# A change to a kernel

A Trainium2 kernel in Tile. Each change is traced through the code before it is run; then its result is given, and at the end why.

## The inputs

From the reference program:

~~~python
kernel_name = 'mk_flamingo_gated_d2_seqx_r4_040c79'
~~~

The reference program's inputs, by name, type and shape:

~~~text
x: float32 [2, 1024, 256]
ctx_768: float32 [2, 154, 192]
g_xattn: float32 [2]
g_ffn: float32 [2]
L0_xattn_Wq: float32 [256, 1024]
L0_xattn_Wk: float32 [192, 1024]
L0_xattn_Wv: float32 [192, 1024]
L0_xattn_Wo: float32 [1024, 256]
L0_xattn_bo: float32 [256]
L0_ffn_W1: float32 [8, 256, 1024]
L0_ffn_b1: float32 [8, 1024]
L0_ffn_W2: float32 [8, 512, 256]
L0_ffn_b2: float32 [8, 256]
L0_ffn_Wr: float32 [256, 8]
L0_ffn_br: float32 [8]
L1_xattn_Wq: float32 [256, 1024]
L1_xattn_Wk: float32 [192, 1024]
L1_xattn_Wv: float32 [192, 1024]
L1_xattn_Wout: float32 [1024, 256]
L1_xattn_bout: float32 [256]
L1_ffn_cn_w1: float32 [256, 256]
L1_ffn_cn_b1: float32 [256]
L1_ffn_cn_w2: float32 [256, 128]
L1_ffn_cn_b2: float32 [128]
L1_ffn_cn_w3: float32 [128, 64]
L1_ffn_cn_b3: float32 [64]
L1_ffn_cn_w4: float32 [64, 1]
L1_ffn_cn_b4: float32 [1]
L1_ffn_gc_w1: float32 [256, 128]
L1_ffn_gc_b1: float32 [128]
L1_ffn_gc_w2: float32 [128, 64]
L1_ffn_gc_b2: float32 [64]
L1_ffn_gc_w3: float32 [64, 1]
L1_ffn_gc_b3: float32 [1]
L1_ffn_adaptive_range: float32 [1]
~~~

## The kernel

This version passes the check below. Parts that the changes do not touch are left out, as marked.

~~~python
import math
from contextlib import ExitStack
import numpy as np
import concourse.bacc as _bacc
import concourse.bass as bass
import concourse.tile as _tile
from concourse import mybir
from concourse._compat import with_exitstack
from concourse.bass_utils import run_bass_kernel_spmd
F32 = mybir.dt.float32
F16 = mybir.dt.float16
I32 = mybir.dt.int32
U32 = mybir.dt.uint32
AF = mybir.ActivationFunctionType
ALU = mybir.AluOpType
AX = mybir.AxisListType
PSUM = bass.MemoryType.PSUM
DRAM = bass.MemoryType.DRAM
P = 128
D = 256
NTOK = 2048
NT = NTOK // P
NB = 2
KEYS = 308
UNITS = 8
UPAD = 320
NCH = UNITS * UPAD // P
EPS = 1e-5
NE = 8
HID = 512
MT = 2 * NTOK // P + NE - 1
FGAP = 3
QTR = UNITS // 2
SX = 16.0
SW = 64.0
SP = 4096.0
SU = 64.0
class Ordered:
    def __init__(self, tc, engine):
        self.tc, self.engine = tc, engine
    def __getattr__(self, name):
        f = getattr(self.engine, name)
        def call(*a, **k):
            ins = f(*a, **k)
            self.tc.keep_in_program_order(ins)
            return ins
        return call
class Engines:
    def __init__(self, tc):
        nc = tc.nc
        self.vector = Ordered(tc, nc.vector)
        self.scalar = Ordered(tc, nc.scalar)
        self.gpsimd = Ordered(tc, nc.gpsimd)
        self.tensor = Ordered(tc, nc.tensor)
        self.sync = nc.sync
class Plan:
    def __init__(self):
        self.slots, self.now, self.count = {}, -6, 0
    def at(self, slot, rank, f, *a):
        assert slot >= self.now
        self.slots.setdefault(slot, []).append((rank, self.count, f, a))
        self.count += 1
    def run(self):
        while self.slots:
            todo = self.slots.get(self.now, [])
            while todo:
                todo.sort(key=lambda e: e[:2])
                rank, _, f, a = todo.pop(0)
                f(*a)
            self.slots.pop(self.now, None)
            self.now += 1
class Kern:
    def __init__(self, ctx, tc, ins, out):
        self.ctx, self.tc, self.ins, self.out = ctx, tc, ins, out
        self.nc = self.pinned = Engines(tc)
    def free_order(self, on):
        self.nc = self.tc.nc if on else self.pinned
    def split_steps(self, hi, lo, src, scale, act=True):
        nc = self.nc
        def high():
            if act:
                nc.scalar.activation(hi, src, AF.Copy, scale=scale)
            else:
                nc.vector.tensor_scalar_mul(hi, src, scale)
        def low():
            nc.vector.scalar_tensor_tensor(lo, src, scale, hi, ALU.mult, ALU.subtract)
        return high, low
    def split(self, *a, **k):
        for f in self.split_steps(*a, **k):
            f()
    def mm3(self, ps, a, b, first=True, last=True):
        mm = self.nc.tensor.matmul
        mm(ps, a[0], b[0], start=first, stop=False)
        mm(ps, a[0], b[1], start=False, stop=False)
        mm(ps, a[1], b[0], start=False, stop=last)
    def consts(self):
        nc, tc, ins = self.nc, self.tc, self.ins
        cp = self.cp
        g = cp.tile([P, 4], F32, name="gates")
        nc.sync.dma_start(g[:, 0:2], ins["g_xattn"].broadcast_to([P, 2]))
        nc.sync.dma_start(g[:, 2:4], ins["g_ffn"].broadcast_to([P, 2]))
        self.tg = cp.tile([P, 4], F32, name="tgates")
        nc.scalar.activation(self.tg, g, AF.Tanh)
        self.tgu = cp.tile([P, 2], F32, name="tgu")
        nc.vector.tensor_scalar_mul(self.tgu, self.tg[:, 0:2], SU / (SX * SW))
    def layernorm(self, pool, xt, hl, tag="ln", bufs=3):
        nc = self.nc
        st = pool.tile([P, 6], F32, name=f"{tag}_st", bufs=bufs)
        mv = pool.tile([P, 2], F32, name=f"{tag}_mv", bufs=bufs)
        rs = pool.tile([P, 1], F32, name=f"{tag}_rs", bufs=bufs)
        xn = pool.tile([P, D], F32, name=f"{tag}_xn", bufs=bufs)
        def moments():
            nc.vector.bn_stats(st, xt)
            nc.vector.bn_aggr(mv, st)
            nc.gpsimd.tensor_scalar(rs, mv[:, 1:2], EPS, 1.0 / (SX * SX), ALU.add, ALU.mult)
            nc.gpsimd.tensor_tensor(rs, rs, self.nhalf, ALU.pow)
        def scale():
            nc.vector.tensor_scalar(xn, xt, mv[:, 0:1], rs, ALU.subtract, ALU.mult)
        def high():
            nc.scalar.copy(hl[:, 0:D], xn)
        def low():
            nc.gpsimd.tensor_tensor(hl[:, D : 2 * D], xn, hl[:, 0:D], ALU.subtract)
        return moments, scale, high, low
    def load_ctx(self, wpool):
        nc, pool = self.nc, self.cp
        cT = self.ins["ctxT"]
        a = wpool.tile([P, KEYS], F32, name="ctx_a")
        b = wpool.tile([P, KEYS], F32, name="ctx_b")
# ... lines 129 to 131 left out
        self.c1 = [pool.tile([P, KEYS], F16, name=f"c1_{i}") for i in range(2)]
        self.c2 = [pool.tile([P, KEYS], F16, name=f"c2_{i}") for i in range(2)]
        def convert():
            self.split(self.c1[0], self.c1[1], a, SX)
            self.split(self.c2[0], self.c2[1], b, SX)
        return convert
    def ctx_weight(self, pool, w, pair, tag, bufs):
        nc = self.nc
        s = slice(pair * D, (pair + 1) * D)
        a = pool.tile([P, D], F32, name="cw_a", bufs=2)
        b = pool.tile([P, D], F32, name="cw_b", bufs=2)
        nc.sync.dma_start(a, w[0:P, s])
        nc.sync.dma_start(b[0:64], w[P:192, s])
        nc.sync.dma_start(b[64:128], w[P:192, s])
        hi, lo, st = (pool.tile([P, D], F16, name=f"{tag}_{n}", bufs=bufs) for n in ("hi", "lo", "st"))
        def convert():
            nc.scalar.activation(hi, a, AF.Copy, scale=SW)
            nc.scalar.activation(st, b, AF.Copy, scale=SW)
            nc.vector.scalar_tensor_tensor(lo, a, SW, hi, ALU.mult, ALU.subtract)
            nc.vector.scalar_tensor_tensor(st[64:128], b[64:128], SW, st[64:128], ALU.mult, ALU.subtract)
        return (hi, lo, st), convert
    def ctx_project(self, o, w, i, k):
        mm = self.nc.tensor.matmul
        hi, lo, st = w
        s = slice(i * P, (i + 1) * P)
        mm(o, hi[:, s], self.c1[0][:, k], start=True, stop=False)
        mm(o, hi[:, s], self.c1[1][:, k], start=False, stop=False)
        mm(o, lo[:, s], self.c1[0][:, k], start=False, stop=False)
        mm(o, st[:, s], self.c2[0][:, k], start=False, stop=False)
        mm(o, st[0:64, s], self.c2[1][0:64, k], start=False, stop=True)
    def pair_jobs(self, dst, w, alloc, batch=None):
        sc = SX / (SX * SW)
        hi, lo = dst
        n = KEYS // 2
        ps = {}
        def project(i):
            ps[i] = alloc()
            self.ctx_project(ps[i][:, :KEYS], w(), i, slice(0, KEYS))
        def place(i):
            self.split(hi[:, i, :KEYS], lo[:, i, :KEYS], ps[i][:, :KEYS], sc)
        def project_b():
            ps[0] = alloc().rearrange("p (i k) -> p i k", i=2)
            for i in range(2):
                self.ctx_project(ps[0][:, i, :n], w(), i, slice(batch * n, (batch + 1) * n))
        def place_b():
            for h in range(2):
                r, k = slice(h * 64, h * 64 + 64), slice(h * n, h * n + n)
                self.split(hi[r, :, k], lo[r, :, k], ps[0][r, :, :n], sc)
        if batch is not None:
            return [(project_b, place_b)]
        return [(lambda: project(0), lambda: place(0)), (lambda: project(1), lambda: place(1))]
    def wo_pair(self, layer, pair, wpool, name, bufs):
        nc = self.nc
        wo = wpool.tile([P, 2, D], F32, name="wqo", bufs=2)
        nc.sync.dma_start(
            wo, self.ins[f"L{layer}_Wo"][pair * D : (pair + 1) * D].rearrange("(u p) d -> p u d", p=P)
        )
        wos = [wpool.tile([P, 2, D], F16, name=f"{name}_{i}", bufs=bufs) for i in range(2)]
        return wos, lambda: self.split(wos[0], wos[1], wo, SW)
    def u_jobs(self, layer, U, VT, wos, pair, alloc):
        nc = self.nc
        tg = self.tgu[:, layer : layer + 1]
        c0 = pair * 5
        jobs = []
        for cc, n in ((0, 2), (2, 1), (3, 2)):
            ps = {}
            def product(cc=cc, n=n, ps=ps):
                ps[0] = alloc()
                for i in range(n):
                    o = ps[0][:, i * D : (i + 1) * D]
                    r0 = (cc + i) * P
                    for j in range(2):
                        lo, hi = max(r0, j * UPAD), min(r0 + P, (j + 1) * UPAD)
                        if lo >= hi:
                            continue
                        k = slice(lo - j * UPAD, hi - j * UPAD)
                        self.mm3(o[lo - r0 : hi - r0], [v[:, j, k] for v in VT], [w[:, j, :] for w in wos()])
            def keep(cc=cc, n=n, ps=ps):
                dst = [t[:, c0 + cc : c0 + cc + n, :].rearrange("p c d -> p (c d)") for t in U]
                src = ps[0][:, : n * D]
                nc.scalar.activation(dst[0], src, AF.Copy, scale=tg)
                nc.vector.scalar_tensor_tensor(dst[1], src, tg, dst[0], ALU.mult, ALU.subtract)
            jobs.append((product, keep))
        return jobs
    def wq_pair(self, layer, ws, pair, wpool):
        nc = self.nc
        s = slice(pair * D, (pair + 1) * D)
        w = wpool.tile([P, 2, D], F32, name="wqo", bufs=2)
        nc.sync.dma_start(w, self.ins[f"L{layer}_Wq"][:, s].rearrange("(k p) d -> p k d", p=P))
        return lambda: self.split(ws[0][:, :, s], ws[1][:, :, s], w, SW)
    def open_arena(self, pool):
        self.W1 = [pool.tile([P, NE, 2, 2 * HID], F16, name=f"arena{k}") for k in range(2)]
        a, b = (t.rearrange("p e i h -> p (e i h)") for t in self.W1)
        n = [0, 0]
        def view(f, i, shape):
            size = math.prod(shape)
            v = f[:, n[i] : n[i] + size]
            n[i] += size
            names = "abcd"[: len(shape)]
            return v.rearrange(f"p ({' '.join(names)}) -> p {' '.join(names)}", **dict(zip(names, shape)))
        self.q = [[view(a, 0, (UNITS, 2 * P)) for _ in range(2)] for _ in range(2)]
        self.xT = [view(a, 0, (4, 2 * P)) for _ in range(2)]
        self.wq0 = [view(a, 0, (2, 1024)) for _ in range(2)]
        self.Pb = [view(b, 1, (2, UNITS // 2, UPAD)) for _ in range(3)]
        self.PT = [view(b, 1, (2, NCH // 2, P)) for _ in range(3)]
    def attention(self, layer, KT, U, wq, bo, get_x, put_x, pools, plan, load_x):
        nc = self.nc
        nb = len(KT)
        G = 2 if layer == 0 else 1
        keys = KEYS // G
        c = (0.125 if layer == 0 else 1.5 * 128**-0.5) / (SX * SX)
        pool, xp, psp, pss, pso = pools
        nblk = 2
        xs, Es, sms, pos, pss_t, pss_q = {}, {}, {}, {}, {}, {}
        at = plan.at
        if not layer:
            self.nhalf = self.cp.tile([P, 1], F32, name="nhalf")
            nc.gpsimd.memset(self.nhalf, -0.5)
        for Pt in self.Pb:
            nc.gpsimd.memset(Pt.rearrange("p i u k -> p (i u) k")[:, :, KEYS:], 0.0)
        def prepare(t):
            blk, i = divmod(t, nblk)
            xT = self.xT[blk % 2]
            xt = xs[t] = get_x(t)
            hl = xp.tile([P, 2 * D], F16, name="xhl")
            steps = self.layernorm(xp, xt, hl)
            def turn():
                steps[3]()
                nc.sync.dma_start(xT[:, :, i * P : (i + 1) * P], hl, transpose=True)
                nc.gpsimd.tensor_tensor(xt, xt, bo, ALU.add)
            return (*steps[:3], turn)
        def project(blk, u0, n):
            xT, q = self.xT[blk % 2], self.q[blk % 2]
            ps = psp.tile([P, 512], F32, name="ps_q")
            for j in range(n):
                u = u0 + j
                for k in range(2):
                    self.mm3(
                        ps[:, j * D : (j + 1) * D],
                        [w[:, k, u * P : (u + 1) * P] for w in wq],
                        [xT[:, k, :], xT[:, 2 + k, :]],
                        first=k == 0,
                        last=k == 1,
                    )
            dst = [a[:, u0 : u0 + n, :].rearrange("p u t -> p (u t)") for a in q]
            return self.split_steps(dst[0], dst[1], ps[:, : n * D], SX / (SX * SW))
        def scores(t, g):
            b = t // (NT // NB) if nb == 2 else 0
            q = self.q[t // nblk % 2]
            ts = slice((t % nblk) * P, (t % nblk) * P + P)
            if g == 0:
                sms[t] = [pool.tile([P, UNITS * G], F32, name=n, bufs=3) for n in ("nm", "sm", "rc")]
            pss_t[t, g] = ps = pss.tile([P, 2, 512], F32, name="ps_s")
            for j in range(2):
                u = 2 * g + j
                self.mm3(ps[:, j, :KEYS], [a[:, u, ts] for a in q], [k[:, u, :] for k in KT[b]])
        def maxima(t, g):
            nm, ps = sms[t][0], pss_t[t, g]
            hs = slice(g * 2 * G, (g + 1) * 2 * G)
            nc.vector.tensor_reduce(
                nm[:, hs],
                ps[:, :, :KEYS].rearrange("p u (g k) -> p u g k", g=G),
                AX.X,
                ALU.max,
                negate=True,
            )
            nc.vector.tensor_scalar_mul(nm[:, hs], nm[:, hs], c)
        def exponent(t, g):
            nm, sm, rc = sms[t]
            ps = pss_t.pop((t, g))
            if g % 2 == 0:
                Es[t, g // 2] = pool.tile([P, UNITS // 2, KEYS], F32, name="E", bufs=3)
            E = Es[t, g // 2]
# ... lines 305 to 315 left out
        def normalize(t, h):
            nm, sm, rc = sms[t]
            hs = slice(4 * h * G, (4 * h + 4) * G)
            nc.vector.reciprocal(rc[:, hs], sm[:, hs])
            nc.vector.tensor_scalar_mul(rc[:, hs], rc[:, hs], SP)
            Ev = Es[t, h].rearrange("p u (g k) -> p (u g) k", g=G)
            nc.gpsimd.tensor_tensor(Ev, Ev, rc[:, hs].unsqueeze(2).broadcast_to([P, 4 * G, keys]), ALU.mult)
        def high(t, h):
            f = nc.vector.tensor_copy if h and layer == 0 else nc.scalar.copy
            f(self.Pb[(2 * t + h) % 3][:, 0, :, :KEYS], Es[t, h])
        def low(t, h):
            Pt = self.Pb[(2 * t + h) % 3]
            e = nc.gpsimd if h and layer == 0 else nc.vector
            e.tensor_tensor(Pt[:, 1, :, :KEYS], Es.pop((t, h)), Pt[:, 0, :, :KEYS], ALU.subtract)
        def turn_p(t, h):
            i = (2 * t + h) % 3
            nc.sync.dma_start(
                self.PT[i].rearrange("p i c k -> p (i c) k"),
                self.Pb[i].rearrange("p i u k -> p (i u k)"),
                transpose=True,
            )
        def weighted(t, g):
            b = t // (NT // NB) if nb == 2 else 0
            if g == 0:
                pos[t] = pso.tile([P, 512], F32, name="ps_o")
            po = pos[t]
            PT = self.PT[(2 * t + g // 2) % 3]
# ... lines 343 to 350 left out
            if g == 3:
                self.side = po[:, D:]
        def begin(t, slot):
            steps = prepare(t)
            steps[0]()
            at(slot + 3, 4, steps[1])
            at(slot + 4, 4, steps[2])
            at(slot + 6, 6, steps[3])
        def finish(t, slot):
            for d, rank, f in put_x(t, pos.pop(t)[:, :D], xs.pop(t)) or ():
                at(slot + d, rank, f)
        def start_q(blk, u, slot):
            hi, lo = project(blk, u, 1)
            at(slot + 1, 0.5, hi)
            at(slot + 1, 2.5, lo)
        def first_q(up):
            steps[up] = project(0, 2 * up, 2)
        def first_q_out(up):
            for f in steps.pop(up):
                f()
# ... lines 371 to 399 left out
        def prepare_pair(t):
            steps = [prepare(i) for i in (t, t + 1)]
            for f in zip(*steps):
                for g in f:
                    g()
        at(-5, 0, prepare_pair, 0)
        at(-1, 6, prepare_pair, 2)
    def gated_bias(self, name, gate, pool):
        nc = self.nc
        b = pool.tile([P, D], F32, name=f"gb_{name}")
        nc.sync.dma_start(b, self.ins[name].broadcast_to([P, D]))
        nc.vector.tensor_scalar_mul(b, b, self.tg[:, gate : gate + 1])
        return b
    def layer0_attention(self, x_in, x_out, xsd, wd, KT1, U1, right):
        nc, tc = self.nc, self.tc
        plan = Plan()
        with ExitStack() as es:
            pool = lambda n, b=1, s=es, **k: s.enter_context(tc.tile_pool(name=n, bufs=b, **k))
# ... lines 418 to 424 left out
            wk = pool("a0_work")
            stage = [ExitStack()]
            wp = pool("a0_w", s=stage[0])
            new_q = lambda: psp.tile([P, 512], F32, name="ps_q")
            new_o = lambda: pso.tile([P, 512], F32, name="ps_o")
            xin = {}
            def load_x(t):
                xin[t] = xp.tile([P, D], F32, name="xin", bufs=10)
                nc.sync.dma_start(xin[t], x_in[t * P : (t + 1) * P, :])
            def put_x(t, ps, xb):
                xo = xp.tile([P, D], F32, name="xo")
                nc.vector.scalar_tensor_tensor(xo, ps, 1.0 / (SP * SU), xb, ALU.mult, ALU.add)
                nc.sync.dma_start(x_out[t * P : (t + 1) * P, :], xo)
                return self.route_tile(t, xp, pso, xo, xsd)
            KT = [[p.tile([P, UNITS, KEYS], F16, name=f"KT{b}_{i}") for i in range(2)] for b, p in enumerate((k0, k1))]
            U = [[p.tile([P, NCH, D], F16, name=f"U{b}_{i}") for i in range(2)] for b, p in enumerate((k0, k1))]
            VT = [[wp.tile([P, 2, UPAD], F16, name=f"VT{b}_{i}") for i in range(2)] for b in range(2)]
            load_x(0)
            load_x(1)
            ctx_convert = self.load_ctx(wp)
            for t in (*KT[0], *VT[0], *VT[1]):
                nc.vector.memset(t, 0.0)
            at = plan.at
            W = {}
            def load_k(p):
                W["k", p] = self.ctx_weight(wp, self.ins["L0_Wk"], p, f"k{p}", 1)
                W["q", p] = self.wq_pair(0, self.wq0, p, wp)
            def convert_k(p):
                W["k", p][1]()
                W.pop(("q", p))()
            def load_v(p):
                W["v", p] = self.ctx_weight(wp, self.ins["L0_Wv"], p, f"v{p}", 1)
                W["o", p] = self.wo_pair(0, p, wp, f"wo{p}", 1)
            def convert_v(p):
                W["v", p][1]()
                W["o", p][1]()
            def k_job(p, b, alloc):
                return self.pair_jobs([t[:, 2 * p : 2 * p + 2] for t in KT[b]], lambda: W["k", p][0], alloc, b)[0]
            def v_job(p, b, alloc):
                return self.pair_jobs(VT[p % 2], lambda: W["v", p][0], alloc, b)[0]
            def u_jobs(p, b, alloc):
                return self.u_jobs(0, U[b], VT[p % 2], lambda: W["o", p][0], p, alloc)
            def vu_jobs(b, alloc):
                u = [u_jobs(p, b, alloc) for p in range(QTR)]
                v = [v_job(p, b, alloc) for p in range(QTR)]
                return [v[0], v[1], *u[0], v[2], *u[1], v[3], *u[2], *u[3]]
# ... lines 471 to 478 left out
            for p in range(QTR):
                product, keep = k_job(p, 0, new_q)
                at(p - 2 if p else -3, 3.3, product)
                if p < 3:
                    at(p - 1, 2.6, convert_k, p + 1)
                at(p - 1, 3.0, keep)
                if p > 1:
                    at(p - 4, 9, load_k, p)
                at(p - 1, 9.2, load_v, p)
                at(p, 4.5, convert_v, p)
            at(0, 9.5, self.moe_consts)
            n, last = 0, None
            for i, (product, keep) in enumerate(vu_jobs(0, new_o)):
                s = 2 + i * 7 // 16
                at(s, 3.5 + 0.02 * i, product)
                if last:
                    at(s, 3.51 + 0.02 * i, last)
                last = keep
            at(9, 2.6, last)
            late = vu_jobs(1, new_q) + [k_job(p, 1, new_q) for p in range(QTR)]
            for i, (product, keep) in enumerate(late):
                at(9 + i, 3.5, product)
                at(10 + i, 2.6, keep)
            early = 10 + len(late)
            def clear():
                for t in KT[1]:
                    nc.gpsimd.memset(t, 0.0)
            at(9, 9, clear)
            for t in range(4, 7):
                at(-2, 9, load_x, t)
            def next_stage():
                stage[0].close()
                stage[0] = ExitStack()
                stage[1:] = [pool("a0_stage", s=stage[0])]
            at(early, 9, next_stage)
            def weight_steps(src, dst, high, low):
                T = {}
                def load():
                    T["w"] = stage[1].tile(list(src.shape), F32, name="raw", bufs=4)
                    nc.scalar.dma_start(T["w"], src)
                    T["h"] = stage[1].tile([P, 2, *src.shape[1:]], F16, name="halves", bufs=3)
                def store():
                    nc.scalar.dma_start(dst, T["h"])
                at(max(high - 5, early), 9.5, load)
                at(high, 4, lambda: self.split_steps(T["h"][:, 0], T["h"][:, 1], T["w"], SW)[0]())
                at(low, 4, lambda: self.split_steps(T["h"][:, 0], T["h"][:, 1], T["w"], SW)[1]())
                at(low + 1, 3, store)
            slot = -(-early // 4) * 4
            for i in range(3 * NE):
                e, k = divmod(i, 2)
                if i < 2 * NE:
                    src = self.ins["L0_W1"][e, k * P : (k + 1) * P, :]
                else:
                    e, k = i - 2 * NE, 2
                    src = self.ins["L0_W2"][e].rearrange("(k p) d -> p k d", p=P)
                dst = wd[k, :, e]
                if k == 2:
                    dst = dst.rearrange("p i (k d) -> p i k d", d=D)
                weight_steps(src, dst, slot + 1 + i % 2, slot + 3 + i % 2)
                slot += 4 * (i % 2)
            def swap():
                kb.close()
                p = pool("k1", s=right, side="right")
                KT1[:] = [p.tile([P, UNITS, KEYS], F16, name=f"KT1_{i}") for i in range(2)]
                U1[:] = [p.tile([P, NCH, D], F16, name=f"U1_{i}") for i in range(2)]
            at(4 * (NT // NB - 1) + 8 + 3, 9, swap)
            at(slot + 1, 9, next_stage)
            VT1 = []
            def load_1(p):
                wp = stage[1]
                if p == 0:
                    VT1[:] = [wp.tile([P, 2, UPAD], F16, name=f"VT1_{i}") for i in range(2)]
                    for t in VT1:
                        nc.gpsimd.memset(t[:, :, KEYS:], 0.0)
                W["k", p] = self.ctx_weight(wp, self.ins["L1_Wk"], p, "k", 2)
                W["v", p] = self.ctx_weight(wp, self.ins["L1_Wv"], p, "v", 2)
                W["o", p] = self.wo_pair(1, p, wp, "wo", 2)
            def convert_1(p):
                W["k", p][1]()
                W["v", p][1]()
                W["o", p][1]()
            def jobs_1(p):
                jobs = self.pair_jobs([t[:, 2 * p : 2 * p + 2] for t in KT1], lambda: W["k", p][0], new_q)
                jobs += self.pair_jobs(VT1, lambda: W["v", p][0], new_q)
                jobs += self.u_jobs(1, U1, VT1, lambda: W["o", p][0], p, new_q)
                for product, keep in jobs:
                    product()
                    keep()
            for p in range(QTR):
                s = slot + 2 + 3 * p
                at(s, 9, load_1, p)
                at(s + 2, 4.5, convert_1, p)
                at(s + 3, 3.6, jobs_1, p)
            at(58, 3.6, self.route_half, 0, xp, new_q)
            self.attention(0, KT, U, self.wq0, bo, xin.pop, put_x, (wk, xp, psp, pss, pso), plan, load_x)
            def reload():
                nc.sync.dma_start(self.W1[0], wd[0])
            at(66, 9, reload)
            plan.run()
            stage[0].close()
    def layer1_attention(self, x1d, ysd, KT, U, wq, x3, o, sums):
        nc, tc = self.nc, self.tc
        plan = Plan()
        with ExitStack() as es:
            pool = lambda n, b=1, s=es, **k: s.enter_context(tc.tile_pool(name=n, bufs=b, **k))
# ... lines 584 to 591 left out
            def load_x(t):
                x1 = xp.tile([P, D], F32, name="x1", bufs=7)
                nc.sync.dma_start(x1, x1d[t * P : (t + 1) * P, :])
                xin[t] = [x1]
                for k in range(2):
                    y = xp.tile([P, D], F32, name=f"yg{k}", bufs=7)
                    c = k * NT + t
                    nc.gpsimd.indirect_dma_start(
                        y, None, ysd, bass.IndirectOffsetOnAxis(self.slot[:, c : c + 1], 0)
                    )
                    xin[t].append(y)
            def get_x(t):
                x, *ys = xin.pop(t)
                for k, y in enumerate(ys):
                    xn = x3[:, t, :] if k else xp.tile([P, D], F32, name="xc")
                    nc.vector.scalar_tensor_tensor(xn, y, self.gate[:, k, t : t + 1], x, ALU.mult, ALU.add)
                    x = xn
                return x
            def put_x(t, ps, xb):
                nc.vector.scalar_tensor_tensor(x3[:, t, :], ps, 1.0 / (SP * SU), xb, ALU.mult, ALU.add)
                return self.ffn_tile(t, xp, pso, x3[:, t, :], o, sums)
# ... lines 613 to 618 left out
    def moe_consts(self):
        nc, cp = self.nc, self.cp
        self.iota = cp.tile([P, P], F32, name="iota")
        nc.sync.dma_start(self.iota, self.ins["c_iota"])
        self.tok = cp.tile([P, NT], F32, name="tok")
        nc.sync.dma_start(self.tok, self.ins["c_tok"])
        self.tri = cp.tile([P, P], F16, name="tri")
        nc.sync.dma_start(self.tri, self.ins["c_tri"])
        self.tri8 = cp.tile([P, NE, NE], F32, name="tri8")
        nc.sync.dma_start(self.tri8, self.ins["c_tri8"])
        self.ones = cp.tile([P, P], F16, name="ones")
        nc.gpsimd.memset(self.ones, 1.0)
        self.br = cp.tile([P, NE], F32, name="br")
        nc.sync.dma_start(self.br, self.ins["L0_br"].broadcast_to([P, NE]))
        wr = cp.tile([P, 2, NE], F32, name="wr")
        nc.sync.dma_start(wr, self.ins["L0_Wr"].rearrange("(k p) e -> p k e", p=P))
        self.wr = [cp.tile([P, 2, NE], F16, name=f"wr{i}") for i in range(2)]
        self.split(self.wr[0], self.wr[1], wr, SW)
        self.logits = cp.tile([P, NT, NE], F32, name="logits")
        self.top = cp.tile([P, NT, NE], F32, name="top")
        self.topi = cp.tile([P, NT, NE], U32, name="topi")
    def side_ps(self, t, pso):
        return self.side if t + 3 < NT else pso.tile([P, 512], F32, name="ps_o")[:, D:]
    def route_tile(self, t, pool, pso, xt, xsd):
        nc = self.nc
        hl = pool.tile([P, 2 * D], F16, name="rhl")
        xT = pool.tile([P, 4, P], F16, name="rxT")
        steps = self.layernorm(pool, xt, hl, "rl", 2)
        ps_l = {}
        def turn():
            steps[3]()
            nc.sync.dma_start(xT, hl, transpose=True)
            nc.sync.dma_start(xsd[t * P : (t + 1) * P, :], hl)
        def logits():
            ps = ps_l[0] = self.side_ps(t, pso)
            n = 0
            for k in range(2):
                for i in range(2):
                    for j in range(2):
                        nc.tensor.matmul(
                            ps[:, :NE], xT[:, 2 * i + k, :], self.wr[j][:, k, :], start=n == 0, stop=n == 7
                        )
                        n += 1
        def largest():
            ps = ps_l[0]
            lg = self.logits[:, t, :]
            nc.vector.scalar_tensor_tensor(lg, ps[:, :NE], 1.0 / (SX * SW), self.br, ALU.mult, ALU.add)
            nc.vector.max(self.top[:, t, :], lg)
            nc.vector.max_index(self.topi[:, t, :], self.top[:, t, :], lg)
        return tuple(zip((1, 2, 3, 4, 11, 12), (4, 4, 4, 6, 3, 4), (*steps[:3], turn, logits, largest)))
    def route_half(self, b, pool, alloc):
        nc, cp = self.nc, self.cp
        V = nc.vector
        HT = NT // NB
        ts = slice(b * HT, (b + 1) * HT)
        if b == 0:
            self.oh = cp.tile([P, 2, NT, NE], F32, name="r_oh")
            self.M = cp.tile([P, NT, NE], F16, name="r_M")
            self.rank = cp.tile([P, 2, NT], F32, name="r_rank")
            self.rhi = cp.tile([P, 2, NT], F32, name="r_hi")
            self.rlo = cp.tile([P, 2, NT], F32, name="r_lo")
        oh, M = self.oh[:, :, ts, :], self.M[:, ts, :]
        idx = pool.tile([P, 2, HT], F32, name="r_idx")
# ... lines 682 to 690 left out
        ps = alloc()[:, : HT * NE]
        mm = nc.tensor.matmul
        flat = M.rearrange("p t e -> p (t e)")
        mm(ps, self.tri, flat, start=True, stop=False)
# ... lines 695 to 700 left out
        sel = pool.tile([P, 2, HT, NE], F32, name="r_sel")
        for k in range(2):
            V.tensor_tensor(sel[:, k], oh[:, k], ps.rearrange("p (t e) -> p t e", e=NE), ALU.mult)
        rank, hi, lo = (t[:, :, ts] for t in (self.rank, self.rhi, self.rlo))
        V.tensor_reduce(rank, sel, AX.X, ALU.add)
        ri = pool.tile([P, 2, HT], I32, name="r_i")
# ... lines 707 to 710 left out
    def route_rows(self, b, e):
        for k in range(2):
            for t in range(b * NT // NB, (b + 1) * NT // NB):
                e.tensor_scalar(
                    self.row[:, k, t, :],
                    self.iota,
                    self.rlo[:, k, t : t + 1],
                    self.tok[:, t : t + 1],
                    ALU.is_equal,
                    ALU.mult,
                )
    def route(self, pool, alloc):
        nc, cp = self.nc, self.cp
        V = nc.vector
        st = lambda n, shape, dt=F32: pool.tile(shape, dt, name=n)
# ... lines 726 to 740 left out
        tiles = st("r_tiles", [P, NE])
# ... lines 742 to 770 left out
        self.source = cp.tile([P, MT], I32, name="source")
# ... lines 772 to 782 left out
        self.expert = cp.tile([P, MT], I32, name="expert")
        V.tensor_copy(self.expert, ef)
        slot = st("r_slot", [P, 2 * NT])
        V.scalar_tensor_tensor(slot, tile, float(P), self.rlo.rearrange("p k t -> p (k t)"), ALU.mult, ALU.add)
        self.slot = cp.tile([P, 2 * NT], I32, name="slot")
# ... lines 788 to 794 left out
        self.gate = cp.tile([P, 2, NT], F32, name="gate")
# ... lines 796 to 798 left out
    def experts(self, pool, psh, psy, W2, xsd, ysd):
        nc = self.nc
        W1 = self.W1
        ET = mybir.EngineType
        why = "the expert index is clamped to 0..7 when it is made"
        def row(w, e, *rest):
            return w[(slice(None), bass.ds(e, 1), *rest)].rearrange("p o f -> p (o f)")
        live = {}
        def fetch(j):
            xg = pool.tile([P, 2 * D], F16, name="xg", bufs=3)
# ... lines 809 to 818 left out
            bias = pool.tile([P, 2 * HID + D], F32, name="bias", bufs=5)
            nc.sync.dma_start(bias, self.ins["L0_b"][bass.ds(e, 1), :].broadcast_to([P, 2 * HID + D]))
            live[j] = {"xg": xg, "b": bias}
        def turn(j):
            L = live[j]
            L["xT"] = pool.tile([P, 4, P], F16, name="xgT", bufs=3)
            nc.sync.dma_start(L["xT"], L["xg"], transpose=True)
        def hidden(j):
            L = live[j]
# ... lines 828 to 835 left out
            for half in range(2):
                ps = L[half] = psh.tile([P, HID], F32, name=f"ps_h{half}")
# ... lines 838 to 846 left out
        def gate(j):
            L = live[j]
            a = pool.tile([P, HID], F32, name="m_a", bufs=2)
            nc.vector.scalar_tensor_tensor(a, L["b"][:, :HID], SX * SW, L[0], ALU.mult, ALU.add)
            sl = pool.tile([P, HID], F32, name="m_s", bufs=2)
            nc.scalar.activation(sl, a, AF.Silu, scale=1.0 / (SX * SW))
            g = L["g"] = pool.tile([P, HID], F32, name="m_g", bufs=2)
            nc.vector.scalar_tensor_tensor(g, L["b"][:, HID : 2 * HID], SX * SW, L[1], ALU.mult, ALU.add)
            nc.gpsimd.tensor_tensor(g, g, sl, ALU.mult)
        def high(j):
            L = live[j]
            hl = L["hl"] = pool.tile([P, 2, HID], F16, name="m_hl", bufs=2)
            nc.scalar.activation(hl[:, 0], L["g"], AF.Copy, scale=SX / (SX * SW))
        def low(j):
            L = live[j]
            hl = L["hl"]
            nc.vector.scalar_tensor_tensor(hl[:, 1], L["g"], SX / (SX * SW), hl[:, 0], ALU.mult, ALU.subtract)
            L["aT"] = pool.tile([P, 8, P], F16, name="m_aT", bufs=2)
            nc.sync.dma_start(L["aT"], hl.rearrange("p i h -> p (i h)"), transpose=True)
        def output(j):
            L = live[j]
            ps = L["y"] = psy.tile([P, 512], F32, name="ps_y")
            for k in range(4):
                self.mm3(
                    ps[:, :D],
                    [L["aT"][:, k, :], L["aT"][:, 4 + k, :]],
                    [row(W2, L["e"], i, slice(k * D, (k + 1) * D)) for i in range(2)],
                    first=k == 0,
                    last=k == 3,
                )
        def store(j):
            L = live.pop(j)
            y = pool.tile([P, D], F32, name="m_y", bufs=3)
            nc.vector.scalar_tensor_tensor(y, L["b"][:, 2 * HID :], SX * SW, L["y"][:, :D], ALU.mult, ALU.add)
            nc.sync.dma_start(ysd[j * P : (j + 1) * P, :], y)
# ... lines 882 to 895 left out
    def ffn_consts(self, pool, wpool):
        nc, ins = self.tc.nc, self.ins
        self.cn = {}
        w = wpool.tile([P, 2, 256], F32, name="cnr_w1")
        nc.sync.dma_start(w, ins["cn_w1"].rearrange("(k p) m -> p k m", p=P))
        self.cn["w1"] = [pool.tile([P, 2, 256], F16, name=f"cn_w1_{i}") for i in range(2)]
        self.split(*self.cn["w1"], w, SW)
        for n, kt, m in (("w2", 2, 128), ("w3", 1, 64)):
            self.cn[n] = pool.tile([P, kt, m], F32, name=f"cn_{n}")
            nc.sync.dma_start(self.cn[n], ins[f"cn_{n}"].rearrange("(k p) m -> p k m", p=P))
        w = wpool.tile([64, 1], F32, name="cnr_w4")
        nc.sync.dma_start(w, ins["cn_w4"])
        self.cn["w4"] = pool.tile([64, P], F32, name="cn_w4")
        nc.vector.tensor_copy(self.cn["w4"], w.broadcast_to([64, P]))
        self.gc = {}
        for n, kt, m in (("w1", 2, 128), ("w2", 1, 64)):
            self.gc[n] = pool.tile([P, kt, m], F32, name=f"gc_{n}")
            nc.sync.dma_start(self.gc[n], ins[f"gc_{n}"].rearrange("(k p) m -> p k m", p=P))
        w = wpool.tile([64, 1], F32, name="gcr_w3")
        nc.sync.dma_start(w, ins["gc_w3"])
        self.gc["w3"] = pool.tile([64, P], F32, name="gc_w3")
        nc.vector.tensor_copy(self.gc["w3"], w.broadcast_to([64, P]))
        for d, pre, cols in ((self.cn, "cn", (("b1", 2), ("b2", 1), ("b3", 0))), (self.gc, "gc", (("b1", 1), ("b2", 0)))):
            for n, k in cols:
                r = P if k else 64
                d[n] = pool.tile([r, max(k, 1)], F32, name=f"{pre}_{n}")
                nc.sync.dma_start(d[n], ins[f"{pre}_{n}"].rearrange("(k p) o -> p (k o)", p=r))
        for d, n, src in ((self.cn, "b4", "cn_b4"), (self.gc, "b3", "gc_b3")):
            d[n] = pool.tile([P, 1], F32, name=src)
            nc.sync.dma_start(d[n], ins[src].broadcast_to([P, 1]))
            nc.vector.tensor_scalar_mul(d[n], d[n], 0.5)
        self.sgn = pool.tile([P, 1], F32, name="sgn")
        nc.sync.dma_start(self.sgn, ins["c_sgn"])
        ar = pool.tile([P, 1], F32, name="ar")
        nc.sync.dma_start(ar, ins["adaptive_range"].broadcast_to([P, 1]))
        self.sar = pool.tile([P, 1], F32, name="sar")
        nc.vector.tensor_tensor(self.sar, ar, self.sgn, ALU.mult)
        self.slope = pool.tile([P, 1], F32, name="slope")
        nc.vector.tensor_scalar_mul(self.slope, self.sar, 0.3)
        self.ident = pool.tile([P, P], F32, name="ident")
        nc.sync.dma_start(self.ident, ins["c_ident"])
    def global_net(self, pool, psp, sums, A):
        nc, gc = self.nc, self.gc
        tile = lambda n, c=1: pool.tile([P, c], F32, name=n)
        m, h1, h2, th = tile("gc_m", 2), tile("gc_h1"), tile("gc_h2"), tile("gc_th")
        def mean():
            nc.vector.tensor_reduce(m, sums, AX.X, ALU.add)
            nc.vector.tensor_scalar_mul(m, m, 2.0 / (NTOK * SX))
        def first():
            ps = psp.tile([P, 512], F32, name="ps_f")
            for k in range(2):
                nc.tensor.matmul(ps[:, :1], gc["w1"][:, k, :], m[:, k : k + 1], start=k == 0, stop=k == 1)
            nc.scalar.activation(h1, ps[:, :1], AF.Gelu, bias=gc["b1"])
        def second():
            ps = psp.tile([P, 512], F32, name="ps_f")
            nc.tensor.matmul(ps[:64, :1], gc["w2"][:, 0, :], h1, start=True, stop=True)
            nc.scalar.activation(h2[:64], ps[:64, :1], AF.Gelu, bias=gc["b2"])
        def third():
            ps = psp.tile([P, 512], F32, name="ps_f")
            nc.tensor.matmul(ps[:, :1], gc["w3"], h2[:64], start=True, stop=True)
            nc.scalar.activation(th, ps[:, :1], AF.Tanh, bias=gc["b3"], scale=0.5)
        def finish():
            nc.vector.tensor_scalar_mul(th, th, 0.7)
            nc.vector.tensor_tensor(A, th, self.sar, ALU.mult)
            nc.vector.scalar_tensor_tensor(A, self.sgn, 0.1, A, ALU.mult, ALU.add)
        return mean, first, second, third, finish
    def ffn_tile(self, t, pool, pso, xt, o, sums):
        nc = self.nc
        st = pool.tile([P, 6], F32, name="f_st", bufs=4)
        mv = pool.tile([P, 2], F32, name="f_mv", bufs=4)
        rs = pool.tile([P, 1], F32, name="f_rs", bufs=4)
        xn = pool.tile([P, D], F32, name="f_xn")
        ps_t = {}
        def moments():
            nc.vector.bn_stats(st, xt)
            nc.vector.bn_aggr(mv, st)
            nc.gpsimd.tensor_scalar(rs, mv[:, 1:2], EPS, 1.0 / (SX * SX), ALU.add, ALU.mult)
            nc.gpsimd.tensor_tensor(rs, rs, self.nhalf, ALU.pow)
        def scale():
            nc.vector.tensor_scalar(xn, xt, mv[:, 0:1], rs, ALU.subtract, ALU.mult)
        def turn():
            ps = ps_t[0] = self.side_ps(t, pso)
            for k in range(2):
                nc.tensor.transpose(ps[:, k * P : (k + 1) * P], xn[:, k * P : (k + 1) * P], self.ident)
        def keep():
            blk, i = divmod(t, 4)
            for k in range(2):
                nc.scalar.activation(
                    o[blk][k][:, i * P : (i + 1) * P],
                    ps_t[0][:, k * P : (k + 1) * P],
                    AF.Copy,
                    accum_out=sums[:, k, t : t + 1],
                )
        return (0, 3.6, moments), (8, 4, scale), (11, 3, turn), (12, 4, keep)
    def ffn_cycle(self, pool, psp, o, A):
        nc, cn = self.nc, self.cn
        sc = 1.0 / (SX * SW)
        s = {}
        tile16 = lambda n: pool.tile([P, 512], F16, name=n)
        tile32 = lambda n, **k: pool.tile([P, 512], F32, name=n, **k)
        V = nc.vector
        def o_high():
            s["o"] = [(tile16(f"f_oh{k}"), tile16(f"f_ol{k}")) for k in range(2)]
            nc.scalar.copy(s["o"][0][0], o[0])
            V.tensor_copy(s["o"][1][0], o[1])
        def o_low():
            for k in range(2):
                V.tensor_tensor(s["o"][k][1], o[k], s["o"][k][0], ALU.subtract)
        def l1():
            s["p1"] = []
            for m in range(2):
                ps = psp.tile([P, 512], F32, name="ps_f")
                for k, xk in enumerate(s["o"]):
                    self.mm3(
                        ps, [t[:, k, m * P : (m + 1) * P] for t in cn["w1"]], xk, first=k == 0, last=k == 1
                    )
                s["p1"].append(ps)
        def g1():
            s["h1"] = [tile32(f"f_a{m}") for m in range(2)]
            for m in range(2):
                nc.scalar.activation(s["h1"][m], s["p1"][m], AF.Gelu, bias=cn["b1"][:, m : m + 1], scale=sc)
        def l2():
            ps = s["p2"] = psp.tile([P, 512], F32, name="ps_f")
            for k in range(2):
                nc.tensor.matmul(ps, cn["w2"][:, k, :], s["h1"][k], start=k == 0, stop=k == 1)
        def g2():
            s["h2"] = tile32("f_b")
            nc.scalar.activation(s["h2"], s["p2"], AF.Gelu, bias=cn["b2"])
        def l3():
            ps = s["p3"] = psp.tile([P, 512], F32, name="ps_f")
            nc.tensor.matmul(ps[:64], cn["w3"][:, 0, :], s["h2"], start=True, stop=True)
        def g3():
            s["h3"] = tile32("f_c")
            nc.scalar.activation(s["h3"][:64], s["p3"][:64], AF.Gelu, bias=cn["b3"])
        def l4():
            ps = s["p4"] = psp.tile([P, 512], F32, name="ps_f")
            nc.tensor.matmul(ps, cn["w4"], s["h3"][:64], start=True, stop=True)
        def g4():
            s["th"] = tile32("f_th")
            nc.scalar.activation(s["th"], s["p4"], AF.Tanh, bias=cn["b4"], scale=0.5)
        def c0():
            s["cs"] = tile32("f_cs")
            V.tensor_scalar(s["cs"], s["th"], self.slope, A(), ALU.mult, ALU.add)
            s["d"] = [tile32(f"f_d{k}") for k in range(2)]
            for k in range(2):
                nc.gpsimd.tensor_tensor(s["d"][k], s["cs"], o[1 - k], ALU.mult)
        def c1():
            new = [tile32(f"f_o{k}", bufs=5) for k in range(2)]
            for k in range(2):
                V.tensor_tensor(new[k], o[k], s["d"][k], ALU.subtract if k else ALU.add)
            o[:] = new
        return o_high, o_low, l1, g1, l2, g2, l3, g3, l4, g4, c0, c1
    def ffn(self, pool, psp, o, sums, x3, out):
        nc = self.nc
        NBK = NTOK // 512
        A = {}
        gsteps = {}
        for b in range(NB):
            A[b] = pool.tile([P, 1], F32, name=f"gc_A{b}", bufs=1)
            gsteps[b] = self.global_net(pool, psp, sums[:, :, 8 * b : 8 * b + 8], A[b])
        g = pool.tile([P, 1], F32, name="f_g")
        nc.vector.tensor_scalar_mul(g, self.tg[:, 3:4], 1.0 / SX)
        def final(b, i):
            def f():
                ps = psp.tile([P, 512], F32, name="ps_f")
                for k in range(2):
                    nc.tensor.transpose(ps[:, k * P : (k + 1) * P], o[b][k][:, i * P : (i + 1) * P], self.ident)
                t = 4 * b + i
                y = pool.tile([P, D], F32, name="f_y", bufs=4)
                nc.vector.scalar_tensor_tensor(y, ps[:, :D], g, x3[:, t, :], ALU.mult, ALU.add)
                nc.sync.dma_start(out[t * P : (t + 1) * P, :], y)
            return f
# ... lines 1068 to 1075 left out
        live = {}
# ... lines 1077 to 1089 left out
def kernel_body(ctx, tc, ins, out):
    k = Kern(ctx, tc, ins, out)
    k.cp = ctx.enter_context(tc.tile_pool(name="const", bufs=1))
    dp = ctx.enter_context(tc.tile_pool(name="dram", bufs=1, space=DRAM))
    x1d = dp.tile([NTOK, D], F32, name="x1d")
    xsd = dp.tile([NTOK, 2 * D], F16, name="xsd")
    ysd = dp.tile([MT * P, D], F32, name="ysd")
    wd = dp.tile([3, P, NE, 2, 2 * HID], F16, name="wd")
    KT1, U1, wq1 = [], [], []
    right = ExitStack()
    with ExitStack() as es:
        pool = lambda n, b=1, s=es, **a: s.enter_context(tc.tile_pool(name=n, bufs=b, **a))
        k.open_arena(ctx.enter_context(tc.tile_pool(name="arena", bufs=1)))
# ... lines 1103 to 1105 left out
        W2 = pool("w2").tile([P, NE, 2, 2 * HID], F16, name="W2")
        nc.sync.dma_start(W2, wd[2])
        wq1 += [
            right.enter_context(tc.tile_pool(name=f"wq1_{i}", bufs=1, side="right")).tile([P, 2, 1024], F16, name=f"wq1_{i}")
            for i in range(2)
        ]
        with ExitStack() as es2:
# ... lines 1113 to 1115 left out
            k.route(rp, lambda: psr.tile([P, 512], F32, name="ps_r"))
# ... lines 1117 to 1122 left out
    with ExitStack() as es:
        pool = lambda n, b=1, **a: es.enter_context(tc.tile_pool(name=n, bufs=b, **a))
        cpool = pool("ffn_c")
        x3 = cpool.tile([P, NT, D], F32, name="x3")
        sums = cpool.tile([P, 2, NT], F32, name="f_sums")
        with tc.tile_pool(name="ffn_raw", bufs=1) as wp:
            k.ffn_consts(cpool, wp)
        o = [[cpool.tile([P, 512], F32, name=f"f_o{b}_{i}") for i in range(2)] for b in range(4)]
# ... lines 1131 to 1134 left out
def const_inputs():
    p = np.arange(P)
    return {
        "c_iota": np.tile(p.astype(np.float32), (P, 1)),
        "c_ident": np.eye(P, dtype=np.float32),
        "c_sgn": np.where(p < 64, 1.0, -1.0).astype(np.float32)[:, None],
        "c_tok": (p[:, None] + P * np.arange(NT)[None, :]).astype(np.float32),
        "c_tri": (p[:, None] < p[None, :]).astype(np.float16),
        "c_tri8": np.tile((np.arange(NE)[None, :] <= np.arange(NE)[:, None]).astype(np.float32), (P, 1, 1)),
    }
def kernel(x, ctx_768, g_xattn, g_ffn, **w):
# ... lines 1146 to 1172 left out
    ins = {
        n: nc.dram_tensor(f"in_{n}_dram", v.shape, mybir.dt.from_np(v.dtype), kind="ExternalInput").ap()
        for n, v in arrays.items()
    }
    out = nc.dram_tensor("out_0_dram", (NTOK, D), F32, kind="ExternalOutput").ap()
# ... lines 1178 to 1183 left out
~~~

## The check

Each version is built for the chip and then run in the instruction-level simulator with its race detector on. The run must end, and the outputs must be finite and agree with the reference within bounds. A version can fail by a data race, a semaphore race, a deadlock, NaN or inf, wrong values, a read of memory that it has not written, or a refusal by the build. The simulator fills memory that was never written with NaN and refuses most reads of bytes that still belong to an earlier tile. Tile gives a tile its slot at its first write; tiles of one tag take their slots in the order in which the code first writes them, while other ready work may be reordered; a deadlock over slots is found when the kernel is built.

## Change 1, to the kernel above

~~~diff
--- before.py
+++ after.py
@@ -161,14 +161,17 @@
         mm(o, st[0:64, s], self.c2[1][0:64, k], start=False, stop=True)
     def pair_jobs(self, dst, w, alloc, batch=None):
         sc = SX / (SX * SW)
-        hi, lo = dst
         n = KEYS // 2
         ps = {}
+        def at_unit(i):
+            if isinstance(dst[1], int):
+                return [t[:, 2 * dst[1] + i, :KEYS] for t in dst[0]]
+            return [t[:, i, :KEYS] for t in dst]
         def project(i):
             ps[i] = alloc()
             self.ctx_project(ps[i][:, :KEYS], w(), i, slice(0, KEYS))
         def place(i):
-            self.split(hi[:, i, :KEYS], lo[:, i, :KEYS], ps[i][:, :KEYS], sc)
+            self.split(*at_unit(i), ps[i][:, :KEYS], sc)
         def project_b():
             ps[0] = alloc().rearrange("p (i k) -> p i k", i=2)
             for i in range(2):
@@ -176,7 +179,7 @@
         def place_b():
             for h in range(2):
                 r, k = slice(h * 64, h * 64 + 64), slice(h * n, h * n + n)
-                self.split(hi[r, :, k], lo[r, :, k], ps[0][r, :, :n], sc)
+                self.split(*(t[r, :, k] for t in dst), ps[0][r, :, :n], sc)
         if batch is not None:
             return [(project_b, place_b)]
         return [(lambda: project(0), lambda: place(0)), (lambda: project(1), lambda: place(1))]
@@ -514,9 +517,9 @@
             def weight_steps(src, dst, high, low):
                 T = {}
                 def load():
-                    T["w"] = stage[1].tile(list(src.shape), F32, name="raw", bufs=4)
+                    T["w"] = stage[1].tile(list(src.shape), F32, name="raw", bufs=3)
                     nc.scalar.dma_start(T["w"], src)
-                    T["h"] = stage[1].tile([P, 2, *src.shape[1:]], F16, name="halves", bufs=3)
+                    T["h"] = stage[1].tile([P, 2, *src.shape[1:]], F16, name="halves", bufs=2)
                 def store():
                     nc.scalar.dma_start(dst, T["h"])
                 at(max(high - 5, early), 9.5, load)
@@ -525,11 +528,10 @@
                 at(low + 1, 3, store)
             slot = -(-early // 4) * 4
             for i in range(3 * NE):
-                e, k = divmod(i, 2)
+                k, e = divmod(i, NE)
                 if i < 2 * NE:
                     src = self.ins["L0_W1"][e, k * P : (k + 1) * P, :]
                 else:
-                    e, k = i - 2 * NE, 2
                     src = self.ins["L0_W2"][e].rearrange("(k p) d -> p k d", p=P)
                 dst = wd[k, :, e]
                 if k == 2:
@@ -542,33 +544,35 @@
                 KT1[:] = [p.tile([P, UNITS, KEYS], F16, name=f"KT1_{i}") for i in range(2)]
                 U1[:] = [p.tile([P, NCH, D], F16, name=f"U1_{i}") for i in range(2)]
             at(4 * (NT // NB - 1) + 8 + 3, 9, swap)
-            at(slot + 1, 9, next_stage)
             VT1 = []
             def load_1(p):
-                wp = stage[1]
                 if p == 0:
-                    VT1[:] = [wp.tile([P, 2, UPAD], F16, name=f"VT1_{i}") for i in range(2)]
+                    stage.append(pool("a0_stage1", s=stage[0]))
+                    VT1[:] = [stage[2].tile([P, 2, UPAD], F16, name=f"VT1_{i}") for i in range(2)]
                     for t in VT1:
                         nc.gpsimd.memset(t[:, :, KEYS:], 0.0)
-                W["k", p] = self.ctx_weight(wp, self.ins["L1_Wk"], p, "k", 2)
-                W["v", p] = self.ctx_weight(wp, self.ins["L1_Wv"], p, "v", 2)
-                W["o", p] = self.wo_pair(1, p, wp, "wo", 2)
+                wp = stage[2]
+                W["k", p] = self.ctx_weight(wp, self.ins["L1_Wk"], p, "k", 1)
+                W["v", p] = self.ctx_weight(wp, self.ins["L1_Wv"], p, "v", 1)
+                W["o", p] = self.wo_pair(1, p, wp, "wo", 1)
             def convert_1(p):
                 W["k", p][1]()
                 W["v", p][1]()
                 W["o", p][1]()
-            def jobs_1(p):
-                jobs = self.pair_jobs([t[:, 2 * p : 2 * p + 2] for t in KT1], lambda: W["k", p][0], new_q)
-                jobs += self.pair_jobs(VT1, lambda: W["v", p][0], new_q)
-                jobs += self.u_jobs(1, U1, VT1, lambda: W["o", p][0], p, new_q)
-                for product, keep in jobs:
-                    product()
-                    keep()
+            pending = [lambda: None]
             for p in range(QTR):
-                s = slot + 2 + 3 * p
+                s = 59 + 4 * p
                 at(s, 9, load_1, p)
                 at(s + 2, 4.5, convert_1, p)
-                at(s + 3, 3.6, jobs_1, p)
+                jobs = self.pair_jobs([KT1, p], lambda p=p: W["k", p][0], new_q)
+                jobs += self.pair_jobs([VT1, 0], lambda p=p: W["v", p][0], new_q)
+                jobs += self.u_jobs(1, U1, VT1, lambda p=p: W["o", p][0], p, new_q)
+                for i, (product, keep) in enumerate(jobs):
+                    n = s + 3 + i // 2
+                    at(n, 3.6 + 0.02 * i, product)
+                    at(n, 3.61 + 0.02 * i, pending[-1])
+                    pending.append(keep)
+            at(n + 1, 3.6, pending[-1])
             at(58, 3.6, self.route_half, 0, xp, new_q)
             self.attention(0, KT, U, self.wq0, bo, xin.pop, put_x, (wk, xp, psp, pss, pso), plan, load_x)
             def reload():
~~~

### Trace

1. The hunks, in order.
   - `pair_jobs`: `at_unit(i)` replaces `hi, lo = dst`. `dst` may now be `[list, int]`, indexed late. `place_b` iterates over `dst`.
   - `weight_steps`: tag `raw` goes from 4 slots to 3, tag `halves` from 3 to 2. Load, high, low and store times are unchanged.
   - Weight loop: `k, e = divmod(i, NE)` replaces the per-expert order, touching the order of writes to `wd`.
   - `next_stage` at `slot + 1` is removed. `load_1` opens `a0_stage1` in `stage[0]`, kept as `stage[2]`.
   - Layer 1 weight tags go from 2 to 1 slot.
   - `jobs_1` becomes separate products and keeps from slot 59, tag `ps_q`, with `pending` holding the last keep.

2. Does `at_unit` reach the right tiles? For layer 1, `[KT1, p]` has an int at index 1, so unit `2*p + i` of each of the two tiles is written, columns 0 to 307. `[VT1, 0]` gives units 0 and 1. The lists are filled by `swap` (slot 39) and `load_1(0)` (slot 59), and are read when `place` runs, from slot 62. Layer 0 uses `batch`, where `dst` holds two APs or tiles, so `place_b` unpacks hi and lo as before. This closes on `return [t[:, 2 * dst[1] + i, :KEYS] for t in dst[0]]`.

3. Does the new weight order cover `wd`? i = 0 gives k 0, e 0; i = 7 gives (0, 7); i = 8 gives (1, 0); i = 15 gives (1, 7); i = 16 gives (2, 0); i = 23 gives (2, 7). `i < 2 * NE` selects W1 exactly for k 0 and 1, and the rest take W2. Each of the 24 blocks is written once. `reload` at slot 66 reads `wd[0]`, whose last item, i = 7, has slot 44, low at 48 and store at 49. That write is emitted before the read, so the dependency is seen.

4. Space. `raw` and `halves` tiles are each 4096 bytes per partition, so `a0_stage` is 5 * 4096 = 20480.
   - `a0_stage1`: VT1 2 * 1280 = 2560; cw_a and cw_b 2 * 2 * 1024 = 4096; k and v 6 * 512 = 3072; wqo 2 * 2048 = 4096; wo 2 * 1024 = 2048. Sum 15872.
   - Together 36352. The earlier `a0_w`: ctx 2 * 1232 = 2464, VT 5120, cw 4096, k 6144, v 6144, wqo 4096, wo 8192. Sum 36256.
   The excess is about 100 bytes over the earlier peak of the same region, before padding. The total limit cannot be formed from printed lines; growth is small.

5. Timetable of the weight stream. `late` has 4 + 12 + 4 = 20 entries, so `early` is 30 and `slot` starts at 32.
   - i = 0: load 30, high 33, low 35, store 36.
   - i = 1: load 30, high 34, low 36, store 37.
   - i = 2: load 32, high 37, low 39, store 40.
   - i = 3: load max(38 - 5, 30) = 33, high 38, low 40.
   - i = 4: load 36, high 41, low 43.
   - i = 5: load 37, high 42, low 44.

6. Do two `halves` suffice? The first write is the high step. Item 2 writes at 37, after item 0's store at 36. Item 3 writes at 38, after item 1's store at 37. Item 22 (slot 76) writes at 77, and item 20's store is at 76. Every release precedes the new write in program order, so this one closes.

7. Do three `raw` slots suffice? Item 3 takes item 0's slot. Its first write is `nc.scalar.dma_start(T["w"], src)` at slot 33, rank 9.5. Item 0's last reader is its low step, `scalar_tensor_tensor` on the vector engine, at slot 35, rank 4. The load stands two slots ahead of the release it needs. Item 5 repeats it: load at 37, against item 2's low at 39. Even items are fine: item 4's load at 36, rank 9.5, follows item 1's low at 36, rank 4. With four slots item 3 had a free slot, and item 5 at 37 followed item 1's low at 36; four was the smallest count meeting these times.

8. Is that only a delay? `self.scalar = Ordered(tc, nc.scalar)`, and `call` runs `keep_in_program_order` on every instruction, `dma_start` included. Only `self.sync` is unpinned. So all scalar work of slots 34 and 35 stays behind the item 3 load. The pinned order itself holds the ACT queue behind that load.
   The vector engine is pinned too: item 0's low at slot 35 stays behind all earlier vector work of slot 34 and of slot 35 below rank 4.

9. Does any of that vector work need scalar work of slot 34 or 35? `start_q` places `hi` at `slot + 1`, rank 0.5, and `lo` at rank 2.5. `split_steps` makes `hi` a scalar activation and `lo` a vector instruction that reads it. Both ranks are below 4. Its callers are left out (371 to 399), but eight units per block of two tiles, at four slots a tile as `4 * (NT // NB - 1) + 8 + 3` implies, is about one per slot.
   `low(t, 0)` on the vector also reads what `high(t, 0)` wrote with `nc.scalar.copy`, once per tile. Through `normalize`, vector work reads `sm`, whose writer lies in left-out lines.

10. The cycle, on that reading: item 3's load waits for item 0's low; that low waits behind a vector `lo` of slot 34 or 35; that `lo` waits for its scalar `hi`; that `hi` is pinned behind the load. High of item 0, at 33 rank 4, precedes the load and does not break it. Even if slots 34 and 35 held no such pair, the same inversion returns at 37/39, 41/43 and on through the later tiles.

11. The remaining places.
   - Single weight tags: pair p's last U product is at s + 6, rank 3.72, and pair p + 1 converts at s + 6, rank 4.5, after it.
   - VT1: pair p + 1 places V from slot s + 8, after the U products at s + 5 and s + 6.
   - `pending[-1]` is evaluated at scheduling, so each keep follows the next product; the last keep is at `n + 1` = 78. No PSUM tile loses its reader.
   - `lambda p=p` binds the pair.
   - `stage.append` makes index 2, since `next_stage` set index 1 at slot 30.

12. Weighing. Indexing, `wd` coverage and the layer 1 schedule close. The fault is the third `raw` slot: a pinned scalar DMA needs a vector read placed two slots later, behind vector work that needs scalar work after the DMA. The exact calls per slot are partly unseen, which leaves some doubt. The forecast is a slot deadlock, found at build.

Verdict before the run: it deadlocks (chance of passing: 14 in 100).

### Result

The version deadlocked.

~~~text
DeadlockException: Deadlock detected!
Tile cw_a_4049 (needed by I-4051, InstDMACopy from kernel.py::143) is waiting for a slot of tag 'cw_a' (without tag= or offset=, a tile's tag is its name) of pool 'a0_stage1' (bufs=2); all of that tag's slots are held by cw_a_3818, cw_a_3826.
Tile cw_b_4050 (needed by I-4052, InstDMACopy from kernel.py::144) is waiting for a slot of tag 'cw_b' (without tag= or offset=, a tile's tag is its name) of pool 'a0_stage1' (bufs=2); all of that tag's slots are held by cw_b_3819, cw_b_3827.
Tile xin_2525 (needed by I-2526, InstDMACopy from kernel.py::436) is waiting for a slot of tag 'xin' (without tag= or offset=, a tile's tag is its name) of pool 'a0_x' (bufs=10); all of that tag's slots are held by xin_1087, xin_1324, xin_1566, xin_1802, xin_2065, xin_224, xin_226, xin_2305, xin_617, xin_865.
Tile wqo_4270 (needed by I-4271, InstDMACopy from kernel.py::189) is waiting for a slot of tag 'wqo' (without tag= or offset=, a tile's tag is its name) of pool 'a0_stage1' (bufs=2); all of that tag's slots are held by wqo_3834, wqo_4065.
Tile raw_2419 (needed by I-2420, InstDMACopy from kernel.py::44) is waiting for a slot of tag 'raw' (without tag= or offset=, a tile's tag is its name) of pool 'a0_stage' (bufs=3); all of that tag's slots are held by raw_2256, raw_2259, raw_2361.
Tile ps_s_2487 (needed by I-2488, InstMatmult from kernel.py::44) is waiting for a slot of tag 'ps_s' (without tag= or offset=, a tile's tag is its name) of pool 'a0_pss' (bufs=2); all of that tag's slots are held by ps_s_2370, ps_s_2427.
If the tiles on a line above must be live at the same time, raise bufs= for their tag or give some of them another tag.
  line 1182, in kernel: with _tile.TileContext(nc) as tc:
~~~

## Trying a fix

Steps 7 to 10 found it. The message's raw_2419 is item 3, waiting at bufs=3 behind raw_2256, raw_2259 and raw_2361, items 0 to 2; the other waits follow. Loads must come after the low step three items earlier, which keeps three slots.

~~~diff
--- before.py
+++ after.py
@@ -523,5 +523,5 @@
                 def store():
                     nc.scalar.dma_start(dst, T["h"])
-                at(max(high - 5, early), 9.5, load)
+                at(max(high - 3, early), 9.5, load)
                 at(high, 4, lambda: self.split_steps(T["h"][:, 0], T["h"][:, 1], T["w"], SW)[0]())
                 at(low, 4, lambda: self.split_steps(T["h"][:, 0], T["h"][:, 1], T["w"], SW)[1]())
~~~

Item 3 now loads at slot 35, rank 9.5, after item 0's low at rank 4; item 5 loads at 39, after item 2's low. Item 4 loads at 38, after item 1's low at 36. The pattern repeats every four slots. Each load still precedes its high step, and two `halves` suffice. No space is added. The remaining risk is the unseen total with `a0_stage1` open beside `a0_stage`, or a `ps_q` wait in the new layer 1 jobs. Chance of passing: 83 in 100.

The patched version passed the check.

The run confirms that the later load removes the block with three `raw` and two `halves` slots, and that the space total is accepted; the patched version was not run on a chip. It cures the fault for the check and gives up only load lead, five slots to three at most. "Loads must come after the low step" is stricter than shown: closing the cycle also takes vector work from left-out lines.

## Why change 1 failed

The rule is that a pinned instruction which needs a slot should be emitted after the last read that frees it. Otherwise the pinned work behind it can include what that last read waits for. It comes from `keep_in_program_order` in `Ordered`, together with the slot given at a tile's first write.

Before the change `bufs=4` protected these lines: item 3 took a free slot, and items 4 and 5, at 36 and 37, followed the lows of 35 and 36.

On a chip. The build stops while the instructions are being ordered, so no program exists and nothing reaches a chip.

The trace in hindsight. The forecast was right. Step 7 decided it, with item 3's load at 33 against item 0's low at 35, and step 8 made the late release a block; both hold. Step 1 is loose in one number: slot 59 is the first layer 1 load, and the products begin at 62; nothing rests on it. Steps 9 and 10 rested on left-out callers for the slot of each `start_q`. The result settles the doubt in step 12 that a cycle closes, but not which vector instruction closes it. The closings of steps 3, 6 and 11 are consistent with the patched version passing, which keeps those lines. Step 4 left the space total open; the patched version keeps every slot count of the change, so that total was accepted.

To carry over. When a change lowers `bufs` of a tag whose first write is on an engine kept in program order, or moves such a first write earlier or the last read of a tile later, list each tile's first write and the last read of the tile whose slot it takes, by slot and rank; a first write emitted before that read can close a cycle, on its own engine or through another pinned engine.
